# A change to a kernel

A Trainium2 kernel in raw Bass. Each change is traced through the code before it is run; then its result is given, and at the end why.

## The inputs

The reference program's inputs, by name, type and shape:

~~~text
x: float32 [8, 128, 512]
itok_B_1_7: int32 [8]
itok_Bx16_0_63: int32 [8, 16]
itok_B_207_1644: int32 [8]
L0_cond_weight: float32 [512, 512]
L0_cond_bias: float32 [512]
L0_cond_lora_a_weights: float32 [8, 16, 512]
L0_cond_lora_b_weights: float32 [8, 512, 16]
L0_cond_scaling_factors: float32 [8]
L0_attn_w_qkv: float32 [768, 512]
L0_attn_b_qkv: float32 [768]
L0_attn_w_dense: float32 [512, 512]
L0_attn_b_dense: float32 [512]
L0_cond2_Wq: float32 [4096, 512]
L0_cond2_Wk: float32 [1024, 512]
L0_cond2_Wv: float32 [1024, 512]
L0_cond2_Wo: float32 [512, 4096]
L0_cond2_q_norm_w: float32 [128]
L0_cond2_k_norm_w: float32 [128]
L0_cond2_k_cache: float32 [64, 32, 8, 128]
L0_cond2_v_cache: float32 [64, 32, 8, 128]
L0_ffn_W: float32 [512, 512]
L0_ffn_b: float32 [512]
L0_ffn_A: float32 [64, 512]
L0_ffn_B: float32 [512, 64]
L0_ffn_gate_w: float32 [4, 512]
L0_ffn_gate_b: float32 [4]
~~~

## The kernel

This version passes the check below. Parts that the changes do not touch are left out, as marked.

~~~python
from contextlib import ExitStack
import numpy as np
import concourse.bass as bass
from concourse import mybir
ALU = mybir.AluOpType
ACT = mybir.ActivationFunctionType
AX = mybir.AxisListType
F32 = mybir.dt.float32
F32R = mybir.dt.float32r
BF16 = mybir.dt.bfloat16
I32 = mybir.dt.int32
P = 128
B, S, D = 8, 128, 512
# ... lines 14 to 26 left out
FOUR = 4
LAST = B - 1
# ... lines 29 to 36 left out
def wait(eng, sem, value):
    if isinstance(value, int) and value <= 0:
        return
    eng.wait_ge(sem, value)
def hold(eng):
    eng.nop(nofuse=True)
def wide(ap, n):
    return ap.unsqueeze(2).broadcast_to([ap.shape[0], ap.shape[1], n])
def over(ap, n):
    return ap.unsqueeze(1).broadcast_to([ap.shape[0], n, ap.shape[1]])
def gather_four(nc, sp, t, pages, kv_dram, gathered, first):
    _, four = nc.values_load_multi_w_load_instructions(pages[0:1, first:first + FOUR], engines=(mybir.EngineType.SP,),
                                                       min_val=0, max_val=PAGES - 1)
    for k in range(FOUR):
        n = first + k
        sp.dma_start(kv_dram[n // NPP, :, n % NPP], t["kv"][bass.ds(four[k], 1)].rearrange("a g n -> (a g) n")).then_inc(gathered, 16)
def phase1(nc, ctx, t, x1t_h, x1t_l, ident, consts, raw, raw_in, x1_dram, kv_dram, pages, gathered, ps):
    with ExitStack() as memory:
        sb = lambda n, s, d=F32: memory.enter_context(nc.sbuf_tensor("a_" + n, s, d))
        sem = lambda n: ctx.enter_context(nc.semaphore("a_" + n))
        SC, PT, M0, M1, M2 = (0, 1, 2, 3), 4, 5, 6, 7
        ROWS = 32
        NQK = H1 + G1
        wc = sb("wc", [P, KT, D])
        la = sb("la", [P, KT, P])
        lb = sb("lb", [P, D])
        wq = sb("wq", [P, KT, QKV1])
        load_tables, load_key_row, table_angles, table_masks, table_cosines, table_products, table_sines = tables(nc, ctx, memory, t, consts)
        b_qkv = sb("b_qkv", [P, QKV1])
        xt = sb("xt", [P, KT, P])
        yt = sb("yt", [P, KT, P])
        low = sb("low", [P, P])
        qkv = sb("qkv", [P, QKV1])
        rope_a = sb("rope_a", [P, NQK, D1])
        rope_b = sb("rope_b", [P, NQK, D1])
        qr = sb("qr", [P, D])
        kr = sb("kr", [P, G1, 4, D1])
        b_cond = sb("b_cond", [P, KT])
        cos = sb("cos", [P, D1])
        sin = sb("sin", [P, D1])
        adapters = sb("adapters", [P, B], I32)
        adapter_f = sb("adapter_f", [P, B])
        which = sb("which", [P, 1])
        chosen = sb("chosen", [P, B])
        ls = sb("ls", [P, 1])
        bd = sb("bd", [P, KT, 2, P])
        qt = sb("qt", [P, KT, P])
        sm = sb("sm", [P, 2, 4, P])
        pr = sb("pr", [P, 4, 4, P])
        pt = sb("pt", [P, 2, 8, 4, P])
        vz = sb("vz", [P, 2, G1, 2, D1])
        cxt_h, cxt_l = sb("cxt_h", [P, KT, P], F32R), sb("cxt_l", [P, KT, P], F32R)
        wd_h, wd_l = sb("wd_h", [P, KT, D], F32R), sb("wd_l", [P, KT, D], F32R)
        b_dense = sb("b_dense", [P, D])
        causal = sb("causal", [P, P])
        blocks = sb("blocks", [P, 2])
        xin = sb("xin", [P, D])
        xb = sb("xb", [P, 2, D])
        x1 = sb("x1", [P, 2, D])
        mn = sb("mn", [P, H1])
        rs = sb("rs", [P, H1])
        ri = sb("ri", [P, H1])
        scrap = sb("scrap", [P, 2 * D1])
        la_in, lb_in, b_cond_in, kv_in = sem("la_in"), sem("lb_in"), sem("b_cond_in"), sem("kv_in")
        wc_in = [sem(f"wc_in{o}") for o in range(KT)]
        qkv_in, rest_in, ids_in = sem("qkv_in"), sem("rest_in"), sem("ids_in")
        adapters_in, id_sb, chosen_sb = sem("adapters_in"), sem("id_sb"), sem("chosen_sb")
        xt_in, xin_in = sem("xt_in"), sem("xin_in")
        low_ps, low_sb, yt_ps, yt_sb = sem("low_ps"), sem("low_sb"), sem("yt_ps"), sem("yt_sb")
        q_ps, kv_ps, qkv_sb = sem("q_ps"), sem("kv_ps"), sem("qkv_sb")
        rope_ab, rope_done, v_sb = sem("rope_ab"), sem("rope_done"), sem("v_sb")
        rope_first, rope_keys_done = sem("rope_first"), sem("rope_keys_done")
        qt_ps, kt_ps, qt_sb, bd_sb = sem("qt_ps"), sem("kt_ps"), sem("qt_sb"), sem("bd_sb")
        sc_ps, masked, exp_done = sem("sc_ps"), sem("masked"), sem("exp_done")
        pt_ps, pv_done = sem("pt_ps"), sem("pv_done")
        pt_sb = [sem("pt_sb_dve"), sem("pt_sb_act")]
        ri_sb, pn_sb, cxt_sb, cxl_sb, zero_sb = sem("ri_sb"), sem("pn_sb"), sem("cxt_sb"), sem("cxl_sb"), sem("zero_sb")
        wd_in, wdh_sb, wdl_sb = sem("wd_in"), sem("wdh_sb"), sem("wdl_sb")
        de_ps, xb_sb, x1_sb, x1_out = sem("de_ps"), sem("xb_sb"), sem("x1_sb"), sem("x1_out")
        xt_ps, xh_sb, xl_sb = sem("xt_ps"), sem("xh_sb"), sem("xl_sb")
        def slots(slot):
            for b in range(-2, B + 1):
# ... lines 119 to 124 stand in the diff
        qkv_small = ((b_qkv, "b_qkv"), (cos, "cos"), (sin, "sin"), (ident, "ident"))
        QKV_LOADS = 1 + len(qkv_small)
        rest = ((blocks, "blocks"), (causal, "causal"), (b_dense, "b_dense"))
        def run_sync(sp, ahead):
            def load(b):
                wait(sp, yt_ps, b)
                sp.dma_start(xt[:], t["xt"][:, :, bass.ds(b, 1), :].rearrange("p k b s -> p k (b s)")).then_inc(xt_in, 16)
            def load_in(b):
                wait(sp, xb_sb, b)
                sp.dma_start(xin[:], t["x"][bass.ds(b, 1)].rearrange("b s d -> (b s) d")).then_inc(xin_in, 16)
            def store(b):
                sp.wait_ge(x1_sb, b + 1)
                sp.dma_start(x1_dram[bass.ds(b, 1)].rearrange("b s d -> (b s) d"), x1[:, b % 2]).then_inc(x1_out, 16)
            cache_rows, first_out_weights = ahead
            load(0)
            sp.dma_start(la[:], t["la"]).then_inc(la_in, 16)
            sp.dma_start(lb[:], t["lb"]).then_inc(lb_in, 16)
            for o in range(KT):
                cols = slice(o * P, (o + 1) * P)
                sp.dma_start(wc[:, :, cols], t["wc"][:, :, cols]).then_inc(wc_in[o], 16)
            sp.dma_start(b_cond[:], t["b_cond"]).then_inc(b_cond_in, 16)
            sp.dma_start(wq[:, :, 0:D], t["wq"][:, :, 0:D]).then_inc(qkv_in, 16)
            for dst, name in qkv_small:
                sp.dma_start(dst[:], t[name]).then_inc(qkv_in, 16)
            sp.dma_start(wq[:, :, D:], t["wq"][:, :, D:]).then_inc(kv_in, 16)
            load_key_row(sp)
            for dst, name in rest:
                sp.dma_start(dst[:], t[name]).then_inc(rest_in, 16)
            sp.dma_start(raw[:, :, 0:D], t["wd"]).then_inc(wd_in, 16)
            sp.wait_ge(ids_in, 16)
            def slot(b):
                if inside(b - 2):
                    store(b - 2)
                if inside(b):
                    load_in(b)
                if b == LAST:
                    cache_rows(Item(0, 0))
                if b == LAST + 1:
                    cache_rows(Item(0, 1))
                    first_out_weights()
                if inside(b + 2) and b > -2:
                    load(b + 2)
                if b == 2:
                    for c in range(KT):
                        sp.wait_ge(wdl_sb, c + 1)
                        sp.dma_start(raw[:, c], t["w2"][0, c]).then_inc(raw_in[c], 16)
                if -2 < b < LAST:
                    for n in range((b + 1) * NPP, (b + 2) * NPP, FOUR):
                        gather_four(nc, sp, t, pages, kv_dram, gathered[b + 1], n)
# ... lines 174 to 179 stand in the diff
                pe.wait_ge(xt_in, 16 * (a + 1))
                wait(pe, xl_sb, a - 2)
                for k in range(KT):
                    mm = pe.matmul(ps[:, M0, 0:P], la[:, k], xt[:, k], start=k == 0, stop=k == KT - 1)
                mm.then_inc(low_ps, 1)
            def cond(a):
                pe.wait_ge(low_sb, a + 1)
                wait(pe, qt_sb, a)
                if a == 0:
                    pe.wait_ge(lb_in, 16)
                for o in range(KT):
                    if a == 0:
                        pe.wait_ge(wc_in[o], 16)
                    for k in range(KT):
                        pe.matmul(ps[:, M1, o * P:(o + 1) * P], wc[:, k, o * P:(o + 1) * P], xt[:, k],
                                  start=k == 0, stop=False)
                    mm = pe.matmul(ps[:, M1, o * P:(o + 1) * P], lb[:, o * P:(o + 1) * P], low[:], start=False, stop=True)
                mm.then_inc(yt_ps, 1)
            def project_q(a):
                if a == 0:
                    pe.wait_ge(qkv_in, 16 * QKV_LOADS)
                pe.wait_ge(yt_sb, a + 1)
                wait(pe, bd_sb, a)
                for k in range(KT):
                    mm = pe.matmul(ps[:, M2, :], yt[:, k], wq[:, k, 0:D], start=k == 0, stop=k == KT - 1)
                mm.then_inc(q_ps, 1)
            def project_kv(a):
                if a == 0:
                    pe.wait_ge(kv_in, 16)
                pe.wait_ge(yt_sb, a + 1)
                for k in range(KT):
# ... lines 211 to 216 stand in the diff
                for k in range(KT):
                    mm = pe.transpose(ps[:, M2, k * P:(k + 1) * P], flat[:, k * P:(k + 1) * P], ident[:])
                mm.then_inc(kt_ps, 1)
            def turn_q(a):
                pe.wait_ge(rope_done, a + 1)
                for k in range(KT):
                    mm = pe.transpose(ps[:, M1, k * P:(k + 1) * P], qr[:, k * P:(k + 1) * P], ident[:])
                mm.then_inc(qt_ps, 1)
            def scores(b, half):
                if half == 0:
                    pe.wait_ge(qt_sb, b + 1)
                    pe.wait_ge(bd_sb, b + 1)
                wait(pe, masked, 8 * b + 4 * half)
                for k in (2 * half, 2 * half + 1):
                    cols = slice(k % 2 * 2 * P, (k % 2 + 1) * 2 * P)
                    for r in range(4):
                        rows = slice(ROWS * r, ROWS * (r + 1))
                        mm = pe.matmul(ps[:, SC[r], cols], qt[rows, k], bd[rows, k].rearrange("p j s -> p (j s)"),
                                       start=True, stop=True)
# ... lines 236 to 243 stand in the diff
            def context(b):
                pe.wait_ge(v_sb, b + 1)
                for odd in range(2):
                    pe.wait_ge(pt_sb[odd], 4 * (b + 1))
                if inside(b + 2):
                    pe.wait_ge(qkv_sb, 2 * (b + 2) + 1)
                else:
                    wait(pe, xl_sb, b)
                bank = context_bank(b)
                for half in range(2):
                    for pair in range(2):
                        for r in range(4):
                            mm = pe.matmul(ps[ROWS * r:ROWS * (r + 1), bank, 2 * P * pair:2 * P * (pair + 1)],
                                           vz[:, b % 2, 4 * half + 2 * pair + r // 2].rearrange("p t d -> p (t d)"),
                                           pt[:, b % 2, 4 * half + r, 2 * pair:2 * pair + 2].rearrange("p j s -> p (j s)"),
                                           start=half == 0 and pair == 0, stop=half == 1 and pair == 1)
                mm.then_inc(pv_done, 1)
            def dense(d):
                if d == 0:
                    pe.wait_ge(wdl_sb, KT)
                pe.wait_ge(cxt_sb, d + 1)
                if context_bank(d) == M0:
                    pe.wait_ge(cxl_sb, d + 1)
                if inside(d + 2):
                    pe.wait_ge(low_sb, d + 3)
                wait(pe, xl_sb, d)
                for k in range(KT):
                    pe.matmul(ps[:, M0, :], cxt_h[:, k], wd_h[:, k], start=k == 0, stop=False)
                    pe.matmul(ps[:, M0, :], cxt_h[:, k], wd_l[:, k], start=False, stop=False)
                pe.wait_ge(cxl_sb, d + 1)
                for k in range(KT):
                    mm = pe.matmul(ps[:, M0, :], cxt_l[:, k], wd_h[:, k], start=False, stop=k == KT - 1)
                mm.then_inc(de_ps, 1)
            def turn_x1(d):
                pe.wait_ge(x1_sb, d + 1)
                for k in range(KT):
                    mm = pe.transpose(ps[:, M0, k * P:(k + 1) * P], x1[:, d % 2, k * P:(k + 1) * P], ident[:])
                mm.then_inc(xt_ps, 1)
            project_next_q, project_next_kv, turn_next_q, turn_next_k, next_scores = ahead
            def slot(b):
                if inside(b - 1):
                    turn_probs(b - 1, 6)
                if b == LAST + 1:
                    pe.wait_ge(masked, 8 * B)
                    next_scores(Item(0, 0), 0)
                if inside(b + 1):
                    cond(b + 1)
                if inside(b - 1):
                    turn_probs(b - 1, 7)
                if inside(b):
                    scores(b, 1)
                if inside(b + 1):
                    project_q(b + 1)
                if b == LAST:
                    pe.wait_ge(qt_sb, B)
                    project_next_q(Item(0, 0))
                if inside(b):
                    turn_probs(b, 0)
                if inside(b + 1):
                    project_kv(b + 1)
                if b == LAST:
                    pe.wait_ge(bd_sb, 1 * B)
                    project_next_kv(Item(0, 0))
                if inside(b):
                    turn_probs(b, 1)
                if b == LAST + 1:
                    project_next_kv(Item(0, 1))
                if inside(b - 1):
                    context(b - 1)
                if inside(b):
                    turn_probs(b, 2)
                if inside(b - 1):
                    dense(b - 1)
                if inside(b):
                    turn_probs(b, 3)
                if inside(b + 1):
                    turn_k(b + 1)
                    turn_q(b + 1)
                if b == LAST:
                    turn_next_q(Item(0, 0))
# ... lines 324 to 338 left out
        def run_scalar(act, ahead):
# ... lines 340 to 366 left out
            def probs_out(b, c):
                act.wait_ge(pt_ps, 8 * b + c + 1)
                wait(act, pv_done, b - 1)
                act.activation(pt[:, b % 2, c].rearrange("p j s -> p (j s)"), ps[:, PT, :], ACT.Copy).then_inc(pt_sb[1], 1)
# ... lines 371 to 377 left out
            def x1_high(d):
                act.wait_ge(xt_ps, d + 1)
                act.activation(x1t_h[:, bass.ds(d, 1)].rearrange("p b k s -> p (b k s)"), ps[:, M0, :], ACT.Copy).then_inc(xh_sb, 1)
# ... lines 381 to 451 left out
        def run_vector(dve, ahead):
# ... lines 453 to 499 left out
            def probs_out(b, c):
                dve.wait_ge(pt_ps, 8 * b + c + 1)
                wait(dve, pv_done, b - 1)
                dve.tensor_copy(pt[:, b % 2, c].rearrange("p j s -> p (j s)"), ps[:, PT, :]).then_inc(pt_sb[0], 1)
# ... lines 504 to 517 left out
            def x1_rest(d):
                dve.wait_ge(xh_sb, d + 1)
                dve.tensor_tensor(x1t_l[:, bass.ds(d, 1)].rearrange("p b k s -> p (b k s)"), ps[:, M0, :],
                                  x1t_h[:, bass.ds(d, 1)].rearrange("p b k s -> p (b k s)"), ALU.subtract).then_inc(xl_sb, 1)
# ... lines 522 to 683 left out
def tables(nc, ctx, memory, t, consts):
    mask_row, cw, sw = consts
    sb = lambda n, s, d=F32: memory.enter_context(nc.sbuf_tensor("t_" + n, s, d))
    sem = lambda n: ctx.enter_context(nc.semaphore("t_" + n))
# ... lines 688 to 760 left out
def phase3(nc, ctx, t, ident, w_h, w_l, x1t_l, cw, sw, raw, hacc, x1_dram, out, ps, x1_out,
           k_ps, qab_sb, kab_sb, wql_sb, wkvl_sb, qtl_sb, knl_sb, mn_sb, pl_sb, h_sb):
    sb = lambda n, s, d=F32: ctx.enter_context(nc.sbuf_tensor("c_" + n, s, d))
    sem = lambda n: ctx.enter_context(nc.semaphore("c_" + n))
# ... lines 765 to 817 left out
    def turn(pe, b):
# ... lines 819 to 822 left out
        for i in range(KT):
            mm = pe.transpose(ps[:, HT, i * P:(i + 1) * P], hacc[:, b, i * P:(i + 1) * P], ident[:])
# ... lines 825 to 850 left out
    def low_rank(pe, b):
# ... lines 852 to 854 left out
        pe.transpose(lowt_of(b), flat(low[:, b % 2]), ident[:]).then_inc(lowt_ps, 1)
# ... lines 856 to 944 left out
def phase2(nc, t, x1t_h, x1t_l, ident, consts, raw, raw_in, half, kv_dram, x1_dram, out, pages, gathered, ps, first_stage):
    mask_row, cw, sw = consts
    with ExitStack() as ctx:
        sb = lambda n, s, d=F32: ctx.enter_context(nc.sbuf_tensor("b_" + n, s, d))
        sem = lambda n: ctx.enter_context(nc.semaphore("b_" + n))
        (sync_first, tensor_first, scalar_first, vector_first, gpsimd_first), (xl_sb, x1_out) = first_stage
        SC, PT, OT, SM, PJQ, PJK = 0, 2, 4, 5, 6, 7
        OUT = (SM, OT, OT, SM)
# ... lines 953 to 995 left out
        turned_row = flat_ps[:, PT * 512:PT * 512 + NK].rearrange("p (i s) -> p i s", s=P)
# ... lines 997 to 1011 left out
        sp_ffn, pe_ffn, act_ffn, dve_ffn, pool_ffn = phase3(
            nc, ctx, t, ident, w_h, w_l, x1t_l, cw, sw, raw, hacc, x1_dram, out, ps, x1_out,
# ... lines 1014 to 1019 left out
        def blocks_of(ap):
            return ap.rearrange("p t (a j) -> p a t j", a=LT)
        block = ctx.enter_context(nc.Block())
        @block.sync
        def _(sp):
            def chunk(g, c):
                if c < KT:
                    wait(sp, wol_sb, KT * (g - 1) + c + 1)
                else:
                    wait(sp, wql_sb, KT * (g + 1))
                    wait(sp, wkvl_sb, g + 1)
                if isinstance(g, int) and g == G:
                    src = t["w3"][c:c + 1]
                else:
                    src = t["w2"][bass.ds(g, 1), c] if c < KT else t["wo2"][bass.ds(g, 1), c - KT]
                sp.dma_start(raw[:, c % KT, 0:src.shape[-1]], src.rearrange("g p n -> (g p) n")).then_inc(raw_in[c % KT], 16)
            def key_rows(m):
                if m.g == 0:
                    sp.wait_ge(gathered[m.b], 16 * NPP)
                wait(sp, kcl_sb, m.n)
                keys = kv_dram[m.b, m.g, :, 0:HD * PSIZE].rearrange("j (d s) -> d j s", d=HD)
                sp.dma_start(ck[:].rearrange("p (j s) -> p j s", s=PSIZE), keys).then_inc(ck_in, 16)
            def value_rows(m):
                wait(sp, vcl_sb, m.n)
                for q in range(LT):
                    rows_of = kv_dram[m.b, m.g, :, HD * PSIZE:].rearrange("(t q) (s d) -> q s t d", q=LT, d=HD)[q]
                    sp.dma_start(cv[q * PSIZE:(q + 1) * PSIZE], rows_of).then_inc(cv_in, 16)
            def blocks_away(m, h):
                d = BY_DMA.index(h)
                sp.wait_ge(blk_sb, len(BY_DMA) * m.n + d + 1)
                wait(sp, moved_in[d], 16 * LT * m.n)
                sp.dma_start(blocks_dram[d], blk[:, d]).then_inc(blk_out[d], 16)
            def blocks_back(m, h):
                d = BY_DMA.index(h)
                sp.wait_ge(blk_out[d], 16 * (m.n + 1))
                wait(sp, ml_sb, len(BY_DMA) * (m.n - 1) + d + 1)
                for c in range(LT):
                    rows_of = blocks_dram[d].rearrange("(a i) (c n) -> c i a n", a=LT, c=LT)[c]
                    sp.dma_start(moved[c * QUAD:(c + 1) * QUAD, d].rearrange("p (a n) -> p a n", a=LT), rows_of).then_inc(moved_in[d], 16)
            def slot(m, one, two, last):
                if m:
                    blocks_away(m, 0)
                    blocks_back(m, 0)
                    blocks_away(m, 1)
                if two:
                    key_rows(two)
                blocks_back(m, 1)
                if two:
                    value_rows(two)
                if m.b in (2, 3, 4, 5):
                    chunk(m.g + 1, m.b - 2)
                if m.b in (6, 7) and m.g + 1 < G:
                    chunk(m.g + 1, KT + m.b - 6)
                if m.b == 0 and m.g > 0:
                    chunk(m.g, KT + 2)
                    chunk(m.g, KT + 3)
            def rows(m):
                key_rows(m)
                value_rows(m)
            def first_out_weights():
                for c in range(KT, 2 * KT):
                    chunk(0, c)
            load_small, load, store = sp_ffn
            sync_first(sp, (rows, first_out_weights))
            slots(sp, slot)
            load_small(sp)
            load(sp)
            store(sp)
        @block.tensor
        def _(pe):
            def three(out, lhs, rhs, start=True, stop=True):
                pe.matmul(out, lhs[0], rhs[0], start=start, stop=False)
                pe.matmul(out, lhs[0], rhs[1], start=False, stop=False)
                return pe.matmul(out, lhs[1], rhs[0], start=False, stop=stop)
            def project(m, bank, cols, done):
                if m.g == 0:
                    pe.wait_ge(xl_sb, m.b + 1)
                for k in range(KT):
                    if m.b == 0 and done is q_ps:
                        pe.wait_ge(wql_sb, KT * (m.g + 1) if m.g == 0 else KT * m.g + k + 1)
# ... lines 1100 to 1105 stand in the diff
            def project_kv(m):
                wait(pe, knl_sb, m.n)
                if m.b == 0:
                    pe.wait_ge(wkvl_sb, m.g + 1)
                project(m, PJK, slice(REP * HD, QKV2), k_ps)
            def turn_q(m):
                pe.wait_ge(qr_sb, m.n + 1)
                pe.wait_ge(qsq_sb, m.n + 1)
                for h in range(REP):
                    mm = pe.transpose(ps[:, PJQ, h * P:(h + 1) * P], ra[:, h], ident[:])
                mm.then_inc(qt_ps, 1)
            def turn_new(m):
                pe.wait_ge(kr_sb, m.n + 1)
                pe.transpose(ps[:, PJK, 0:P], ka[:], ident[:]).then_inc(kn_ps, 1)
            def scores(m, h):
                k = m.b % 2
                if h == 0:
                    pe.wait_ge(qtl_sb, m.n + 1)
                    pe.wait_ge(kcl_sb, m.n + 1)
                    pe.wait_ge(knl_sb, m.n + 1)
                wait(pe, mn_sb, REP * m.n + h)
                q = slice(h * P, (h + 1) * P)
                for bank, place, keys in ((SC, slice(LEAD, 512), slice(0, CUT)), (SC + 1, slice(0, CUT), slice(CUT, NK))):
                    mm = three(ps[:, bank, place], (qt_h[:, k, q], qt_l[:, k, q]), (kt_h[:, k, keys], kt_l[:, k, keys]))
                mm.then_inc(sc_ps, 1)
            def turn_probs(m, h):
                pe.wait_ge(exp_sb, REP * m.n + h + 1)
                wait(pe, pl_sb, len(BY_PE) * m.n + BY_PE.index(h))
                for i in range(NT):
                    mm = pe.transpose(turned_row[:, i], pf[:, h % 2, i * P:(i + 1) * P], ident[:])
                mm.then_inc(pt_ps, 1)
            def value_pairs(m):
                k = m.b % 2
                return [(v_h[:, k, i], v_l[:, k, i], i) for i in range(LT)] + [(vn_h[:, m.b % 4], vn_l[:, m.b % 4], LT)]
            def values_of_highs(m):
                wait(pe, h_sb, REP * m.n - 1)
                pe.wait_ge(vcl_sb, m.n + 1)
                pe.wait_ge(ph_sb, len(BY_PE) * (m.n + 1))
                pe.wait_ge(mh_sb, len(BY_DMA) * (m.n + 1))
                for h, l, i in value_pairs(m):
                    pe.matmul(ps[:, OT, :], h, p_h[:, i], start=i == 0, stop=False)
                    mm = pe.matmul(ps[:, OT, :], l, p_h[:, i], start=False, stop=False)
                mm.then_inc(pvh_ps, 1)
            def values_of_lows(m):
                pe.wait_ge(pl_sb, len(BY_PE) * (m.n + 1))
                pe.wait_ge(ml_sb, len(BY_DMA) * (m.n + 1))
                for h, l, i in value_pairs(m):
                    mm = pe.matmul(ps[:, OT, :], h, p_l[:, i], start=False, stop=i == LT)
                mm.then_inc(pv_ps, 1)
            def out(m, h):
                if h == 0:
                    if m.n == 0:
                        pe.wait_ge(xl_sb, B)
                    pe.wait_ge(ol_sb, m.n + 1)
                    wait(pe, h_sb, REP * m.n)
                if m.b == 0:
                    pe.wait_ge(wol_sb, KT * m.g + h + 1)
                if h == 2:
                    pe.wait_ge(h_sb, REP * m.n + 2)
                tile = slice(h * P, (h + 1) * P)
                three(ps[:, OUT[h], :], (o_h[:, tile], o_l[:, tile]), (wo_h[:, h], wo_l[:, h])).then_inc(wo_ps, 1)
            turn_rows, gate_rows, rest_rows, low_rows, batches = pe_ffn
            def slot(m, one, two, last):
                before = last.before() if last else None
                scores(m, 1)
# ... lines 1171 to 1181 stand in the diff
                if one:
                    turn_new(one)
                turn_probs(m, 2)
                if two:
                    project_q(two)
                if m.n == end.n:
                    gate_rows(pe, 0)
                if m.n == end.n - 1:
                    turn_rows(pe, 0)
                if last:
                    out(last, 0)
                    out(last, 1)
                if one:
                    scores(one, 0)
                if two:
                    project_kv(two)
                if m.n == end.n - 1:
                    turn_rows(pe, 1)
                if m.n == end.n:
                    rest_rows(pe, 0)
                turn_probs(m, 3)
            tensor_first(pe, (project_q, project_kv, turn_q, turn_new, scores))
            slots(pe, slot)
            out(end.before(), 2)
            out(end.before(), 3)
            turn_rows(pe, 2)
            gate_rows(pe, 1)
            values_of_highs(end)
            values_of_lows(end)
            low_rows(pe, 0)
            for h in range(REP):
                out(end, h)
            batches(pe)
        @block.scalar
        def _(act):
            def q_weights(g, c):
                if c == 0:
                    wait(act, q_ps, B * g)
                act.wait_ge(raw_in[c], 16 * (2 * g + 1))
                act.activation(w_h[:, c, 0:D], raw[:, c, 0:D], ACT.Copy).then_inc(wqh_sb, 1)
            def kv_weights(g):
                wait(act, k_ps, B * g)
                cols = slice(D, D + kv_width(g))
                act.activation(w_h[:, :, cols], raw[:, :, cols], ACT.Copy).then_inc(wkvh_sb, 1)
            def out_weights(g, c):
                act.wait_ge(raw_in[c], 16 * (2 * g + 2))
                wait(act, wo_ps, REP * (B * g - 1) + c + 1)
                act.activation(wo_h[:, c], raw[:, c, 0:D], ACT.Copy).then_inc(woh_sb, 1)
            def squares(m):
                act.wait_ge(qab_sb, m.n + 1)
                wait(act, rstd_sb, m.n)
                for h in range(REP):
                    op = act.activation(squares_out[:, h], ps[:, PJQ, h * P:(h + 1) * P], ACT.Square, accum_out=ss[:, h:h + 1])
                op.then_inc(qsq_sb, 1)
            def new_kv(m):
                act.wait_ge(k_ps, m.n + 1)
                wait(act, rstd_sb, m.n)
                act.activation(squares_out[:, REP], ps[:, PJK, 0:HD], ACT.Square, accum_out=ss[:, REP:REP + 1]).then_inc(ksq_sb, 1)
                wait(act, pv_ps, m.n - 3)
                act.activation(vn_h[:, m.b % 4], ps[:, PJK, HD:2 * HD], ACT.Copy).then_inc(vnh_sb, 1)
            def queries(m):
                act.wait_ge(qt_ps, m.n + 1)
                wait(act, sc_ps, REP * (m.n - 1))
                act.activation(qt_h[:, m.b % 2], ps[:, PJQ, :], ACT.Copy).then_inc(qth_sb, 1)
            def cache_keys(m):
                act.wait_ge(ck_in, 16 * (m.n + 1))
                wait(act, sc_ps, REP * (m.n - 1))
                act.activation(kt_h[:, m.b % 2, 0:L], ck[:], ACT.Copy).then_inc(kch_sb, 1)
            def new_keys(m):
                act.wait_ge(kn_ps, m.n + 1)
                act.activation(kt_h[:, m.b % 2, L:], ps[:, PJK, 0:P], ACT.Copy).then_inc(knh_sb, 1)
            def cache_values(m):
                act.wait_ge(cv_in, 16 * LT * (m.n + 1))
                wait(act, pv_ps, m.n - 1)
                act.activation(v_h[:, m.b % 2], cv[:], ACT.Copy).then_inc(vch_sb, 1)
            def turned_by_dve(h):
                return sum(other <= h for other in BY_DMA)
            def turned_by_pe(h):
                return sum(other <= h for other in BY_PE)
            def exponent(m, h):
# ... lines 1262 to 1282 left out
            def output(m):
                act.wait_ge(pv_ps, m.n + 1)
                wait(act, wo_ps, REP * m.n)
                act.activation(o_h[:], ps[:, OT, :], ACT.Copy).then_inc(oh_sb, 1)
# ... lines 1287 to 1339 left out
        def _(dve):
# ... lines 1341 to 1384 left out
            def output(m):
                dve.wait_ge(oh_sb, m.n + 1)
                dve.tensor_tensor(o_l[:], ps[:, OT, :], o_h[:], ALU.subtract).then_inc(ol_sb, 1)
# ... lines 1388 to 1455 left out
        def _(pool):
# ... lines 1457 to 1526 left out
def build_program(nc, t, out):
    x1_dram = nc.dram_tensor("x1", [B, S, D], F32).ap()
    kv_dram = nc.dram_tensor("kv_of_batch", [B, G, NPP, 2 * HD * PSIZE], F32).ap()
    with ExitStack() as ctx:
        sb = lambda n, s, d=F32: ctx.enter_context(nc.sbuf_tensor(n, s, d))
        ident = sb("ident", [P, P])
# ... lines 1533 to 1536 left out
        ps = ctx.enter_context(nc.psum_tensor("ps", [P, 8, 512], F32))
        x1t_h = sb("x1t_h", [P, B, KT, P], F32R)
# ... lines 1539 to 1541 left out
        first_stage = phase1(nc, ctx, t, x1t_h, x1t_l, ident, consts, raw, raw_in, x1_dram, kv_dram, pages, gathered, ps)
        phase2(nc, t, x1t_h, x1t_l, ident, consts, raw, raw_in, half, kv_dram, x1_dram, out, pages, gathered, ps, first_stage)
def host_arrays(**i):
# ... lines 1545 to 1562 left out
    t["wq"] = rows(by_kind(i["L0_attn_w_qkv"]))
# ... lines 1564 to 1572 left out
    t["ident"] = np.eye(P, dtype=np.float32)
# ... lines 1574 to 1605 left out
~~~

## The check

Each version is built for the chip and then run in the instruction-level simulator with its race detector on. The run must end, and the outputs must be finite and agree with the reference within bounds. A version can fail by a data race, a semaphore race, a deadlock, NaN or inf, wrong values, a read of memory that it has not written, or a refusal by the build. The simulator fills memory that was never written with NaN and refuses most reads of bytes that still belong to an earlier tile. The race detector takes semaphore waits and drains, with what follows from them, as order. Queue order serves between TensorE's matmuls and transposes, except in the row-tile case below; on another engine it does not order a compute instruction's write after an earlier compute instruction's read, whatever the distance. It also counts as data races, when nothing orders them, two engines on one PSUM bank and 32-partition quadrant, reads included; two matmuls from different row tiles of one tiling mode into one bank and quadrant; and two Pool instructions in which different Q7 cores both read or both write the same 16 partitions, the cores being counted from each operand's start partition. A wait on an engine's compute instruction covers its earlier compute instructions. Most reads of SBUF or PSUM bytes last written under another tensor's name are refused, padding included.

## Change 1, to the kernel above

~~~diff
--- before.py
+++ after.py
@@ -119,6 +119,7 @@
                 slot(b)
         def inside(b):
             return 0 <= b < B
+        SPARE, SPARE_LATE = {(0, 3): 2, (0, 6): 2}, {(LAST - 1, 4): 5}
         def context_bank(b):
             return M2 if inside(b + 2) else M0
         choice = ((adapters, "adapters"), (ls, "ls"), (which, "which"))
@@ -174,6 +175,12 @@
             slots(slot)
             store(B - 1)
         def run_tensor(pe, ahead):
+            def keep_busy(n):
+                for _ in range(n):
+                    pe.matmul(ps[:, PT, :], ident[:], wq[:, 0, 0:D], start=True, stop=True)
+            def keep_busy_late(n):
+                for _ in range(n):
+                    pe.matmul(ps[:, PT, :], x1t_h[:, 0, 0], x1t_h[:, 0], start=True, stop=True)
             def low_rank(a):
                 if a == 0:
                     pe.wait_ge(la_in, 16)
@@ -211,6 +218,8 @@
                     mm = pe.matmul(ps[:, M1, 0:QKV1 - D], yt[:, k], wq[:, k, D:], start=k == 0, stop=k == KT - 1)
                 mm.then_inc(kv_ps, 1)
             def turn_k(a):
+                if a == 0:
+                    keep_busy(4)
                 pe.wait_ge(rope_keys_done, a + 1)
                 wait(pe, cxl_sb, a - 1)
                 flat = kr[:].rearrange("p g j d -> p (g j d)")
@@ -236,8 +245,10 @@
                         if k % 2 == 1:
                             mm.then_inc(sc_ps, 1)
             def turn_probs(b, c):
+                wait(pe, pt_sb[(c + 1) % 2], 4 * b + (c + 1) // 2)
+                keep_busy(SPARE.get((b, c), 0))
+                keep_busy_late(SPARE_LATE.get((b, c), 0))
                 pe.wait_ge(pn_sb, 8 * b + c + 1)
-                wait(pe, pt_sb[(c + 1) % 2], 4 * b + (c + 1) // 2)
                 for j in range(4):
                     mm = pe.transpose(ps[:, PT, j * P:(j + 1) * P], pr[:, c % 4, j], ident[:])
                 mm.then_inc(pt_ps, 1)
@@ -1100,6 +1111,9 @@
                     mm = three(ps[:, bank, 0:cols.stop - cols.start], (x1t_h[:, m.b, k], x1t_l[:, m.b, k]),
                                (w_h[:, k, cols], w_l[:, k, cols]), k == 0, k == KT - 1)
                 mm.then_inc(done, 1)
+            def keep_busy(n):
+                for _ in range(n):
+                    pe.matmul(ps[:, OT, :], x1t_h[:, 0, 0], x1t_h[:, 0], start=True, stop=True)
             def project_q(m):
                 wait(pe, qtl_sb, m.n)
                 project(m, PJQ, slice(0, REP * HD), q_ps)
@@ -1171,11 +1185,19 @@
                 if before:
                     out(before, 2)
                     out(before, 3)
+                if m.n == 1:
+                    keep_busy(6)
                 if one:
                     turn_q(one)
+                if m.n == 0:
+                    keep_busy(6)
+                if m.n == 1:
+                    keep_busy(3)
                 scores(m, 2)
                 if last:
                     values_of_highs(last)
+                if m.n == 0:
+                    keep_busy(4)
                 scores(m, 3)
                 if last:
                     values_of_lows(last)
~~~

### Trace

1. The hunks, in order.
 (a) Phase 1 gets two constant maps, `SPARE` with keys (0,3) and (0,6), and `SPARE_LATE` with key (LAST-1,4) = (6,4).
 (b) `run_tensor` gets `keep_busy`, which reads `ident` and `wq[:, 0, 0:D]`, and `keep_busy_late`, which reads `x1t_h[:, 0, 0]` and `x1t_h[:, 0]`. Both write `ps[:, PT, :]`, bank 4.
 (c) `turn_k(0)` issues four of them before its waits.
 (d) `turn_probs` moves its `pt_sb` wait above `pn_sb` and puts the spare matmuls between.
 (e) Phase 2's tensor block gets its own `keep_busy`, reading `x1t_h` and writing `ps[:, OT, :]`, also bank 4.
 (f) The phase 2 `slot` issues 6+4 of them at `m.n == 0` and 6+3 at `m.n == 1`.
 No semaphore is added and no increment changes.

2. Names and operands of (a) and (b). `SPARE` sits in `phase1`'s scope and `run_tensor` is nested there, so the closure finds it. `ident` and `x1t_h` are parameters of `phase1`. `ident` is [128,128] and `wq[:, 0, 0:D]` is [128,512], both F32; the output is 512 fp32 columns, exactly one 2 KiB bank. `x1t_h` is `[P, B, KT, P]` in F32R, so `x1t_h[:, 0, 0]` is [128,128], and `x1t_h[:, 0]` is [128,4,128] if KT is D/P = 4. That is 512 moving elements, the limit the Trainium skill gives for a moving operand.

 Could the three-dimensional moving operand be refused against a two-dimensional output? Partition and element counts agree (128 and 512), and the pattern is contiguous along each partition. Printed matmuls such as `bd[rows, k].rearrange("p j s -> p (j s)")` flatten theirs, so no printed line shows this form accepted. The Trainium skill does not say whether the builder compares ranks. No hardware limit is broken; a small risk stays open.

3. `turn_k(0)`: are `ident` and `wq` written by then? Slot -1 runs `project_q(0)` first, with `pe.wait_ge(qkv_in, 16 * QKV_LOADS)`. `QKV_LOADS` is 1+4 = 5, and `run_sync` gives exactly five increments of 16 on `qkv_in`: `wq[:, :, 0:D]`, `b_qkv`, `cos`, `sin`, `ident`. The value 80 needs every load complete, so both operands have landed.

 Is bank 4 in use then? Phase 1's printed banks are SC 0 to 3, M0 to M2 5 to 7, and PT 4. The first printed PT transposes are `turn_probs(0, 0)` in slot 0, and both printed readers wait for `pt_ps`, still 0. No printed reader can meet the four matmuls.

4. `turn_probs(0, 3)`: does a spare matmul hit bank 4 while c = 2 is being read out? The wait is on `pt_sb[(3+1)%2]` = `pt_sb[0]`, value 0 + 4//2 = 2. Even chunks are named as the Vector side's, so count 2 means c = 0 and c = 2 are copied out. Chunk 1 was covered earlier: `turn_probs(0, 2)` waited for `pt_sb[1]` ≥ 1. The copy carries the increment itself, so it has completed. The moved wait is what makes this safe: under the old order the spares could have preceded it.

 For (0,6) the wait is `pt_sb[1]` ≥ 7//2 = 3, so c = 1, 3, 5 are out; c = 4 was covered by the wait for c = 5, `pt_sb[0]` ≥ 3. For (6,4) it is `pt_sb[1]` ≥ 24 + 5//2 = 26, which is 24 from batches 0 to 5 plus c = 1 and 3. Bank 4 is idle each time.

5. Could a reader start while the spares are still writing? The next reader waits for `pt_ps`, raised by the last transpose after the spares. The skill states that matmuls start and complete in program order, so `pt_ps` covers them. The transposes overwrite all four 128-column pieces, so no spare value reaches `probs_out`. The spares carry `start=True, stop=True` and nothing accumulates in bank 4 during phase 1, so clearing its written-bits harms no open group.

6. Row tiles: `scores` uses 32-row tiles, but into banks 0 to 3. `context` uses 32-partition output slices in bank M0 or M2 (5 or 7). No row-tiled matmul goes to bank 4, so the exception for two row tiles in one bank is not met.

7. Does the moved wait make a cycle? Both old waits stood before the first transpose, and both still do. The spares need nothing else and signal nothing. The set of waits before each increment is unchanged, so no edge is added.

8. Lifetime of `wq`: it lies in `memory`, whose space phase 2 may take over. The spares reading it belong to batch 0 (slots 0 and 1), while `project_kv(7)` reads `wq` in slot 6. The new reads come earlier on the same queue than the last old one, so a later owner ordered after that read is ordered after these. Position (6,4) falls near the end of `wq`'s life and uses `x1t_h` instead, which is allocated in `build_program` and outlives phase 1.

9. Is `x1t_h[:, 0]` written before (6,4)? `turn_probs(b, 4)` is called in left-out lines, but chunk 4 follows chunk 3 by its own counts: its `pt_sb` wait needs chunk 3 copied out. `turn_probs(6, 3)` stands after `dense(5)` in slot 6, which has `wait(pe, xl_sb, d)` with d = 5. `x1_rest` raises `xl_sb` after `dve.wait_ge(xh_sb, d + 1)`, and `xh_sb` comes from `x1_high`, so value 5 covers batch 0's ACT write. Later `x1_high` calls write other batch indices, so they do not meet this read.

10. Phase 2, `m.n == 0`: is bank 4 still being read by phase 1? `context(7)` waits `pe.wait_ge(pt_sb[odd], 4 * (b + 1))`, 32 on each of the two. That is all 64 chunks copied out, and `tensor_first` precedes `slots(pe, slot)` on the queue. The late phase 1 writes of `dense` and `turn_x1` are in M0 = 5, which is SM here. So OT is free, and the reads of `x1t_h[:, 0]` stay covered by step 9.

11. `m.n == 1`: does a spare land inside an OT group or under `output`? The spares come before and after `turn_q(one)`, ahead of `values_of_highs(last)` in that slot. With `last` = item 0, that is item 0's first write to OT, and it opens with `start=i == 0`. `output(0)` needs `pv_ps` ≥ 1, raised later by `values_of_lows(0)`. The `out(before, …)` pair, which uses OT at h = 2, would belong to an item before 0, for which `if before:` must fail.

 At `m.n == 0` the last four spares stand between the guarded `values_of_highs(last)` and `values_of_lows(last)` calls, a dangerous place if a group were open. Item 0 has no predecessor, so there is no group to spoil. Even the pairing `last` = m - 1 is fixed by use: `out(end.before(), 2)` and `values_of_highs(end)` follow the loop's end.

12. If `m.n` were a runtime value in some slots, the tests would take the form of the printed `m.n == end.n - 1`. The slot driver is left out, so that is not decided here.

13. Weighing: ordering holds at all placements. The riskiest new accesses are the bank 4 writes before each transpose group, closed by the moved `wait(pe, pt_sb[(c + 1) % 2], 4 * b + (c + 1) // 2)`, and at the phase boundary by `pe.wait_ge(pt_sb[odd], 4 * (b + 1))`. The remaining doubt is the unflattened moving operand. The forecast is that the version passes.

Verdict before the run: it passes the check (chance of passing: 88 in 100).

### Result

The version passed the check. It also gave the right result on a Trainium2 chip.

## Why change 1 passed

A near version read memory that it had not written, or went out of bounds:

~~~text
RuntimeError: Attempt to read data for sbuf tensor a_wq (id: 18) accessed memory that's potentially conflicting with
  - b_w_l (line 955, 
~~~

From that version to this one:

~~~diff
--- before.py
+++ after.py
@@ -120,5 +120,5 @@
         def inside(b):
             return 0 <= b < B
-        SPARE = {(0, 3): 2, (0, 6): 2, (LAST - 1, 4): 1}
+        SPARE, SPARE_LATE = {(0, 3): 2, (0, 6): 2}, {(LAST - 1, 4): 5}
         def context_bank(b):
             return M2 if inside(b + 2) else M0
@@ -179,4 +179,7 @@
                 for _ in range(n):
                     pe.matmul(ps[:, PT, :], ident[:], wq[:, 0, 0:D], start=True, stop=True)
+            def keep_busy_late(n):
+                for _ in range(n):
+                    pe.matmul(ps[:, PT, :], x1t_h[:, 0, 0], x1t_h[:, 0], start=True, stop=True)
             def low_rank(a):
                 if a == 0:
@@ -245,4 +248,5 @@
                 wait(pe, pt_sb[(c + 1) % 2], 4 * b + (c + 1) // 2)
                 keep_busy(SPARE.get((b, c), 0))
+                keep_busy_late(SPARE_LATE.get((b, c), 0))
                 pe.wait_ge(pn_sb, 8 * b + c + 1)
                 for j in range(4):
~~~

The place most likely to break was the filler matmul at `(LAST - 1, 4)`, that is (6, 4). In the near version it read `wq[:, 0, 0:D]`. In slot 6 the queue issues `project_kv(7)`, the last printed phase 1 read of `wq`, before `turn_probs(6, 1)`, so chunk 4 comes after it. The near version's message names `a_wq` and `b_w_l`: the read met bytes that a phase 2 tensor shares. The writer of `w_l` is left out; likely it had been released by the last projection read, which a filler issued afterwards does not hold back.

Here that position calls `keep_busy_late`, which reads `x1t_h[:, 0]`. `build_program` allocates it outside the phase 1 memory stack, and `wait(pe, xl_sb, d)` in `dense(5)` has already ordered its batch 0 writes. The `wq` fillers remain only in `turn_k(0)` and at (0, 3) and (0, 6), ahead of `project_kv(7)`.

The rule that most reads of bytes last written under another tensor's name are refused comes from the check, and the message shows it. The bank 4 writes in `turn_probs` are kept safe by the `pt_sb` wait moved before them, and TensorE order, stated by the Trainium skill, puts them before the transposes.

The trace in hindsight. Steps 8 and 9 decided it: early `wq` readers precede its last projection, and the late one reads initialised, longer-lived `x1t_h`. Step 8 has two false phrases. "Position (6,4) falls near the end of `wq`'s life": it lies past it, since `project_kv(7)` precedes `turn_probs(6, 1)` in slot 6. "The spares reading it belong to batch 0 (slots 0 and 1)": `turn_k(0)` runs in slot -1, so the slots are -1, 0 and 1. The result settles step 2's doubt about the unflattened moving operand: the build accepts it. It also ends step 12's doubt about the `m.n` tests. Steps 9, 11 and 12 leaned on left-out lines for the call of chunk 4 and the slot driver.

To carry over. When a filler instruction is added that reads an existing buffer, find that buffer's last original read on the queue; if the filler comes later and the space is reused by a later phase, it needs an operand that is initialised and lives longer, unless a wait holds the later phase's write back until the filler is done.
